# Causal attention with indexer-chosen top-k keys, then routed expert layers

A Trainium2 kernel in raw Bass, and a series of changes to it. Each change is traced through the code, then its result is given.

`schedule` produces one list of steps, and PE, ScalarE, DVE and Pool each walk that list and run only the steps named in their own `run` table. PE makes the indexer logits, scores and weighted values. ScalarE copies logits into a two-slot `keys` buffer and later writes `side`, which marks each key as above, at or below the edge. DVE finds the largest keys with `peak` and `strike` and turns `side` into `masks`, while Pool finishes the keys, scores them per head and splits the row maxima. Within one block, semaphores order the engines: each ring buffer is rewritten only after a count shows that its earlier readers in that block are done. A fast path uses 32 candidate keys per row, and a general path with 128 runs when the `needed` flag is set.

## The inputs

The reference program's inputs, by name, type and shape:

~~~text
L0_attn_x: float32 [2, 1024, 128]
L0_attn_W_Iq: float32 [128, 128]
L0_attn_W_Ik: float32 [128, 128]
L0_attn_W_Iw: float32 [128, 4]
L0_attn_gate_bias: float32 [4]
L0_attn_head_bias: float32 [16]
L0_attn_W_q: float32 [128, 128]
L0_attn_W_k: float32 [128, 128]
L0_attn_W_v: float32 [128, 128]
L0_attn_W_gv: float32 [128, 128]
L0_attn_W_go: float32 [128, 128]
L0_attn_W_o: float32 [128, 128]
L0_attn_variance_ema: float32 []
L0_ffn_router_w: float32 [128, 14]
L0_ffn_w1: float32 [14, 128, 256]
L0_ffn_b1: float32 [14, 256]
L0_ffn_w2: float32 [14, 256, 128]
L0_ffn_b2: float32 [14, 128]
~~~

## The kernel

This version passes the check below. Parts that the changes do not touch are left out, as marked.

~~~python
import math
from contextlib import ExitStack, contextmanager
import numpy as np
import concourse.bass as bass
from concourse import mybir
ALU = mybir.AluOpType
ACT = mybir.ActivationFunctionType
AX = mybir.AxisListType
F32 = mybir.dt.float32
BF16 = mybir.dt.bfloat16
U32 = mybir.dt.uint32
FP8 = mybir.dt.float8e4
B, T, C = 2, 1024, 128
H, HD = 16, 8
IH, DI = 4, 32
HG = H // IH
SINK = 4
K_BASE, K_MIN, K_MAX = 64, 32, 128
E, F = 14, 256
P = 128
TILES = T // P
N = B * TILES
EPS = 1e-5
LOGIT_MIN, LOGIT_MAX = -85.0, 3e38
TAKEN = -2e38
SINK_KEY = 2.0
DROP = -2.0 ** 100
FUTURE = -1e30
MASK_RING, Q_RING, P_RING = 3, 3, 4
PAIRS = [(0, 0), (0, 1), (1, 0), (1, 1), (0, 2), (2, 0)]
ROWS = HD * len(PAIRS)
SHIFT_ROWS = 3
def heads_at_once(i):
    return HG if i < 2 else 2 if i < 4 else 1
def schedule(rounds):
    select = {n if n <= TILES else n + 1: n for n in range(N)}
    score = {n + 1 if n < TILES else n + 2: n for n in range(N)}
    weigh = {t + 1: n for t, n in score.items()}
    end = {t + 2: n for t, n in score.items()}
    ahead = {t - 1: n for t, n in select.items()}
    steps = [("project", 0), ("rotate", 0), ("index", 0), ("gates", 0), ("gate_values", 0),
             ("stack", 0), ("logits", 0, 0), ("logits", 0, 1), ("exp", 0, 0), ("exp", 0, 1)]
    masked = None
    for t in range(max(end) + 1):
        weighed = []
        if t in weigh:
            n = weigh[t]
            weighed = [(n, g, j) for g in range(IH) for j in range(n % TILES + 1)]
        side = {}
        if t in end:
            side[1] = [("normalise", end[t])]
            side[3] = [("turn", end[t])]
            side[5] = [("mix", end[t])]
            side[8] = [("layernorm", end[t])]
        if t in ahead and t >= 0:
            n = ahead[t]
            side.setdefault(0, []).append(("project", n))
            side.setdefault(2, []).append(("rotate", n))
            side.setdefault(4, []).append(("index", n))
            side.setdefault(6, []).append(("gates", n))
            side.setdefault(7, []).append(("gate_values", n))
        if t in select and t and select[t] not in (TILES, TILES + 1):
            steps.append(("stack", select[t]))
        done, last = 0, None
        for g in range(IH):
            u = None
            if t in select:
                u = IH * select[t] + g + 1
            elif t in ahead and g == IH - 1:
                u = IH * ahead[t]
            if u is not None and (not 2 <= u < IH * N or t + 1 not in select and g == IH - 1 and t in select):
                u = None
            group = (select[t], g) if t in select else None
            if masked:
                steps += [("side", *masked, 0), ("side", *masked, 1)]
            if group:
                steps += [("values_of", *group, 0), ("values_of", *group, 1)]
            if u is not None:
                steps.append(("logits", *divmod(u, IH)))
            for r in range(HG):
                at = IH * g + r
                if t in score:
                    per = HG // heads_at_once(score[t] % TILES)
                    if r % (HG // per) == 0:
                        steps.append(("scores", score[t], g, r // (HG // per)))
                quarter = range(rounds * r // HG, rounds * (r + 1) // HG)
                for q in quarter:
                    if group:
                        steps.append(("peak", *group, q))
                    if q == quarter[0] and masked:
                        if r:
                            steps.append(("drop", *masked, r - 1))
                        if r:
                            steps.append(("tie", *masked, r))
                    if group:
                        steps.append(("strike", *group, q) if q < rounds - 1 else ("edge", *group))
                    if q == quarter[0] and masked and not r:
                        steps.append(("tie", *masked, r))
                    if q == quarter[0] and masked:
                        steps.append(("count", *masked, r))
                if masked and r in (1, 2):
                    steps.append(("side", *masked, r + 1))
                if r == 1 and u is not None:
                    steps.append(("exp", *divmod(u, IH)))
                    if u % IH == IH - 1:
                        steps.append(("limits", u // IH))
                if group and r in (1, 2):
                    steps.append(("values_of", *group, r + 1))
                if r == HG - 1:
                    if masked:
                        steps.append(("drop", *masked, r))
                    if group:
                        steps.append(("need", *group))
                    masked = group
                steps += side.get(at, [])
                upto = len(weighed) * (at + 1) // 16
                for step in weighed[done:upto]:
                    steps.append(("weights", *step))
                    if last:
                        steps.append(("values", *last))
                    last = step
                done = upto
        if last:
            steps.append(("values", *last))
            if last[0] == TILES - 1:
                steps += [("stack", TILES), ("stack", TILES + 1)]
        if t in score:
            steps.append(("shift", score[t]))
    return steps
def build(nc, a, out):
    ctx = ExitStack()
    with ctx:
        def sb(name, shape, dt=F32):
            return ctx.enter_context(nc.sbuf_tensor(name, shape, dt))
        def pb(name, shape, dt=F32):
            return ctx.enter_context(nc.psum_tensor(name, shape, dt))
        def sem(name):
            return ctx.enter_context(nc.semaphore(name))
# ... lines 139 to 145 left out
        GW = 3 * P + IH
# ... lines 147 to 163 left out
        k_idx = sb("k_idx", [P, B, T])
        gates = sb("gates", [P, 4, 2 * P + IH])
        values = sb("values", [P, N, H, HD + 1])
        k_rows = sb("k_rows", [P, H, T], BF16)
        k_stack = k_rows[0:ROWS + SHIFT_ROWS, :, :]
        q_stack = sb("q_stack", [ROWS + SHIFT_ROWS, Q_RING, H, P], BF16)
        keys = sb("keys", [P, 2, T])
        soft = sb("soft", [P, 2, T])
        left = sb("left", [P, T])
        V_RING, SIDE_RING = 4, 2
        scored = sb("scored", [P, V_RING, T])
        top = sb("top", [P, K_MAX])
        side = sb("side", [P, SIDE_RING, T], BF16)
        ties = sb("ties", [P, SIDE_RING, T], BF16)
        zero = sb("zero", [P, 1], BF16)
        top_scored = sb("top_scored", [P, HG, K_MAX])
        above = sb("above", [P, HG, K_MAX])
        top_gated = above[:, 0, :]
        edge_value = sb("edge_value", [P, HG])
        places = sb("places", [P, HG])
        masks = sb("masks", [P, MASK_RING * H, T], FP8)
        indexer_gate = sb("indexer_gate", [P, N, IH])
        head_gate = sb("head_gate", [P, H])
# ... lines 187 to 197 left out
        shift_rest = sb("shift_rest", [P, H])
        shift = sb("shift", [P, 2, 3, H], BF16)
        shiftT = sb("shiftT", [3 * H, 2, P], BF16)
        probs = sb("probs", [P, P_RING, HG, P])
# ... lines 202 to 216 left out
        QT = 4
        x1T = keys[:, 0, :].rearrange("p (a t) -> p a t", a=2)
        carved = [0]
        def carve(*shape):
            at, size = carved[0], math.prod(shape)
            carved[0] += size
            part = left[:, at:at + size]
            return part.rearrange("p (t e) -> p t e", e=shape[1]) if len(shape) == 2 else part
# ... lines 225 to 235 left out
        EXACT_STEPS = 8 + 1 + 31 * 17 + 1 + 2 + 8 + 1 + 6 + 1 + 25 + 1 + 25 + 5 + 1
# ... lines 237 to 264 left out
        def where_needed(eng, general):
            if general:
                with eng.If(eng.value_load(needed[0:1, 0:1], min_val=0, max_val=1) > 0):
                    yield
            else:
                yield
        def attention(general):
            tag = "_general" if general else ""
            ROUNDS = (K_MAX if general else K_MIN) // 8
# ... lines 274 to 279 left out
            rope_loaded = [sem(f"rope_loaded{r}" + tag) for r in range(2)]
            stacked = [sem(f"stacked{r}" + tag) for r in range(2)]
            STACK = 16 * 2 * len(PAIRS)
            means_made, spread_made = sem("means_made" + tag), sem("spread_made" + tag)
            clamped, keys_step, keys_scored = sem("clamped" + tag), sem("keys_step" + tag), sem("keys_scored" + tag)
            logits_made, logits_copied, exp_made, keys_made, tanh_made = (
                sem("logits_made" + tag), sem("logits_copied" + tag), sem("exp_made" + tag), sem("keys_made" + tag), sem("tanh_made" + tag))
            top_step, mask_made = sem("top_step" + tag), sem("mask_made" + tag)
            edge_step, sides_made, tie_step = sem("edge_step" + tag), sem("sides_made" + tag), sem("tie_step" + tag)
            EDGE = 8 if general else 5
            EDGE_FOUND = 5 if general else 2
            scores_made, scores_used = sem("scores_made" + tag), sem("scores_used" + tag)
            shift_split, shift_turned, shift_copied = (
                sem("shift_split" + tag), sem("shift_turned" + tag), sem("shift_copied" + tag))
            shift_loaded = [sem(f"shift_loaded{r}" + tag) for r in range(2)]
            w_made, probs_made, values_done = sem("w_made" + tag), sem("probs_made" + tag), sem("values_done" + tag)
            att_used, att_gated, att_turned, att_copied, mixed = (
                sem("att_used" + tag), sem("att_gated" + tag), sem("att_turned" + tag), sem("att_copied" + tag), sem("mixed" + tag))
            norm_step, norm_stats, norm_root, norm_done = (
# ... lines 299 to 302 left out
            def step_of(n, g, j):
                return first_step[n] + g * (n % TILES + 1) + j
# ... lines 305 to 307 left out
            def piece_of(n, g, k):
                return first_piece[n] + g * (HG // heads_at_once(n % TILES)) + k
            steps = schedule(ROUNDS)
            attention_stage = ExitStack()
            block = attention_stage.enter_context(nc.Block())
            WEIGHTS = 16 * 15
            @block.sync
            def _(sp):
                def load_rope(n):
                    i = n % TILES
                    if n >= 2:
                        sp.wait_ge(rot_used, 2 * (n - 1))
                    sp.dma_start(rope[:, n % 2, :, :], a["rope"][:, i, :, :]).then_inc(rope_loaded[n % 2], 16)
                def stack(n):
                    b, i = divmod(n, TILES)
                    sp.wait_ge(rot_parts, 6 * (n + 1))
                    if n >= Q_RING:
                        sp.wait_ge(values_done, first_step[max(n - Q_RING + 1, b * TILES)])
                    for row, (qp, kp) in enumerate(PAIRS):
                        rows = slice(HD * row, HD * (row + 1))
                        sp.dma_start(q_stack[rows, n % Q_RING, :, :],
                                     parts[:, n % 2, qp, 0:P]).then_inc(stacked[n % 2], 16)
                        sp.dma_start(k_stack[rows, :, i * P:(i + 1) * P],
                                     parts[:, n % 2, kp, P:2 * P]).then_inc(stacked[n % 2], 16)
                def shift_rows(n):
                    sp.wait_ge(shift_copied, n + 1)
                    sp.dma_start(q_stack[ROWS:ROWS + SHIFT_ROWS, n % Q_RING, :, :],
                                 shiftT[:, n % 2, :]).then_inc(shift_loaded[n % 2], 16)
# ... lines 336 to 354 left out
            def _(pe):
                misc_free = [None]
                def take_misc(sem_, value):
                    if misc_free[0]:
                        pe.wait_ge(*misc_free[0])
                    misc_free[0] = (sem_, value)
                def project(n):
                    take_misc(xT_copied, n + 1)
                    if n == 0:
                        pe.wait_ge(x_loaded, 16)
                    nc.tensor.transpose(p_misc[:, 0:P], x1[:, n, :], ident[:]).then_inc(xT_made, 1)
                def rotate(n):
                    take_misc(rot_used, 2 * (n + 1))
                    for m in range(4):
                        last = nc.tensor.matmul(p_misc[:, m * P:(m + 1) * P], w_rot[:, m * P:(m + 1) * P],
                                                xT[:, n % 2, :], start=True, stop=True)
                    last.then_inc(rot_made, 1)
                def index(n):
                    take_misc(idx_copied, 2 * (n + 1))
                    for m in range(2):
                        last = nc.tensor.matmul(p_misc[:, m * P:(m + 1) * P], w_idx[:, m * P:(m + 1) * P],
                                                xT[:, n % 2, :], start=True, stop=True)
                    last.then_inc(idx_made, 1)
                def gate_products(n):
                    take_misc(values_made, n + 1)
                    nc.tensor.matmul(p_misc[:, 0:GW], xT[:, n % 2, :], w_gate[:, :],
                                     start=True, stop=True).then_inc(gates_made, 1)
# ... lines 382 to 395 left out
                def scores(n, g, k):
# ... lines 397 to 399 left out
                    if k == 0:
                        pe.wait_ge(stacked[n % 2], STACK * (n // 2 + 1))
                        pe.wait_ge(mask_made, H * n + HG * (g + 1))
                    piece = piece_of(n, g, k)
                    if piece:
# ... lines 405 to 415 left out
                    last.then_inc(scores_made, 1)
                def shift_rows(n):
                    take_misc(shift_copied, n + 1)
                    pe.wait_ge(shift_split, 5 * (n + 1))
                    nc.tensor.transpose(p_misc_b[0:3 * H, 0:P], shift[:, n % 2, :, :].rearrange("p a h -> p (a h)"),
                                        ident_b[:, :]).then_inc(shift_turned, 1)
# ... lines 422 to 437 left out
                def weigh_values(n, g, j):
# ... lines 439 to 445 left out
                    for hh in range(HG):
                        h = HG * g + hh
                        last = nc.tensor.matmul(p_val[:, h * (HD + 1):(h + 1) * (HD + 1)],
                                                probs[:, q % P_RING, hh, :], values[:, b * TILES + j, h, :],
                                                start=g == 0 and j == 0 and hh == 0,
                                                stop=g == IH - 1 and j == i and hh == HG - 1,
                                                skip_group_check=True)
                    last.then_inc(values_done, 1)
                def turn(n):
                    take_misc(att_copied, n + 1)
                    pe.wait_ge(att_gated, n + 1)
                    nc.tensor.transpose(p_misc[:, 0:P], attg[:, :], ident[:, :]).then_inc(att_turned, 1)
                def mix(n):
                    take_misc(norm_step, 4 * n + 1)
                    nc.tensor.matmul(p_misc[:, 0:C], attT[:, :], w_o[:, :], start=True, stop=True).then_inc(mixed, 1)
                pe.wait_ge(const_made, 1)
                pe.wait_ge(loaded, WEIGHTS)
                run = {"project": project, "rotate": rotate, "index": index, "gates": gate_products, "logits": logits,
                       "scores": scores, "shift": shift_rows, "weights": weights, "values": weigh_values, "turn": turn,
                       "mix": mix}
                with where_needed(pe, general):
# ... lines 467 to 470 left out
            def _(act):
                def project(n):
                    act.wait_ge(xT_made, n + 1)
                    nc.scalar.copy(xT[:, n % 2, :], p_misc[:, 0:P]).then_inc(xT_copied, 1)
                def index(n):
                    b, i = divmod(n, TILES)
                    act.wait_ge(idx_made, n + 1)
                    nc.scalar.copy(q_idx[:, n % 2, :], p_misc[:, 0:P]).then_inc(idx_copied, 1)
                    nc.scalar.copy(k_idx[:, b, i * P:(i + 1) * P], p_misc[:, P:2 * P]).then_inc(idx_copied, 1)
                def gate_tanh(n):
                    act.wait_ge(gates_made, n + 1)
                    if n >= 4:
                        act.wait_ge(att_gated, n - 3)
                    nc.scalar.activation(gates[:, n % 4, :], p_misc[:, P:GW], ACT.Tanh, scale=0.5).then_inc(gates_tanh, 1)
                def logits(n, g):
                    length = (n % TILES + 1) * P
                    u = IH * n + g
                    act.wait_ge(logits_made, u + 1)
                    if u >= 2:
                        act.wait_ge(keys_scored, HG * (u - 1))
                    nc.scalar.copy(keys[:, u % 2, 0:length], p_log[:, 0:length]).then_inc(logits_copied, 1)
                    nc.scalar.activation(soft[:, u % 2, 0:length], p_log[:, 0:length], ACT.Tanh, scale=0.5,
                                         bias=half_bias[:, g:g + 1], accum_out=soft_sum[:, u:u + 1]).then_inc(tanh_made, 1)
                def exponentials(n, g):
                    length = (n % TILES + 1) * P
                    u = IH * n + g
                    act.wait_ge(clamped, u + 1)
                    nc.scalar.activation(keys[:, u % 2, 0:length], keys[:, u % 2, 0:length], ACT.Exp, scale=-1.0,
                                         bias=minus_bias[:, g:g + 1]).then_inc(exp_made, 1)
                    if not general:
                        act.wait_ge(means_made, u + 1)
                        nc.scalar.activation(soft[:, u % 2, 0:length], soft[:, u % 2, 0:length], ACT.Square,
                                             bias=neg_mean[:, u:u + 1],
                                             accum_out=soft_spread[:, u:u + 1]).then_inc(spread_made, 1)
                def side_of_edge(n, g, hh):
                    length = (n % TILES + 1) * P
                    u = IH * n + g
                    m = HG * u + hh
                    if hh == 0:
                        act.wait_ge(edge_step, EDGE * u + EDGE_FOUND)
                    act.wait_ge(keys_scored, m + 1)
                    if m >= SIDE_RING:
                        act.wait_ge(mask_made, m - SIDE_RING + 1)
                    edge = edge_value[:, hh:hh + 1] if general else top_scored[:, hh, K_MIN - 1:K_MIN]
                    nc.scalar.activation(side[:, m % SIDE_RING, 0:length], scored[:, m % V_RING, 0:length], ACT.Sign,
                                         scale=-1.0, bias=edge).then_inc(sides_made, 1)
                def shift_rows(n):
                    act.wait_ge(shift_turned, n + 1)
                    if n >= 2:
                        act.wait_ge(shift_loaded[n % 2], 16 * (n // 2))
                    nc.scalar.copy(shiftT[:, n % 2, :], p_misc_b[0:3 * H, 0:P]).then_inc(shift_copied, 1)
                def weights(n, g, j):
                    q = step_of(n, g, j)
                    act.wait_ge(w_made, q + 1)
                    if q >= P_RING:
                        act.wait_ge(values_done, q - P_RING + 1)
                    nc.scalar.activation(probs[:, q % P_RING, :, :], p_w[q % 2][:, :].rearrange("p (h t) -> p h t", h=HG),
                                         ACT.Exp, scale=1.0 / math.sqrt(HD)).then_inc(probs_made, 1)
                def turn(n):
                    act.wait_ge(att_turned, n + 1)
                    nc.scalar.copy(attT[:, :], p_misc[:, 0:P]).then_inc(att_copied, 1)
                act.wait_ge(const_made, 3)
                run = {"project": project, "index": index, "gates": gate_tanh, "logits": logits, "exp": exponentials,
                       "side": side_of_edge, "shift": shift_rows, "weights": weights, "turn": turn}
# ... lines 535 to 539 left out
            def _(pool):
# ... lines 541 to 556 left out
                def gate_half(n):
                    pool.wait_ge(gates_tanh, n + 1)
                    nc.gpsimd.tensor_scalar(gates[:, n % 4, :], gates[:, n % 4, :], 0.5, 0.5,
                                            op0=ALU.mult, op1=ALU.add).then_inc(gates_ready, 1)
                def logits(n, g):
                    length = (n % TILES + 1) * P
                    u = IH * n + g
                    k = keys[:, u % 2, 0:length]
                    pool.wait_ge(logits_copied, u + 1)
                    nc.gpsimd.tensor_scalar(k, k, LOGIT_MAX, LOGIT_MIN, op0=ALU.min, op1=ALU.max).then_inc(clamped, 1)
                    if not general:
                        pool.wait_ge(tanh_made, u + 1)
                        nc.gpsimd.tensor_scalar(neg_mean[:, u:u + 1], soft_sum[:, u:u + 1], -1.0 / T, (T - length) / T,
                                                op0=ALU.mult, op1=ALU.add).then_inc(means_made, 1)
                def exponentials(n, g):
                    length = (n % TILES + 1) * P
                    u = IH * n + g
                    k = keys[:, u % 2, 0:length]
                    pool.wait_ge(exp_made, u + 1)
                    nc.gpsimd.tensor_scalar(k, k, 1.0, -1.0, op0=ALU.add, op1=ALU.mult).then_inc(keys_step, 1)
                    pool.wait_ge(keys_step, 2 * u + 1)
                    nc.gpsimd.tensor_scalar(k, k, 2.0, 1.0, op0=ALU.add, op1=ALU.mult).then_inc(keys_step, 1)
                    pool.wait_ge(keys_step, 2 * u + 2)
                    nc.gpsimd.memset(keys[:, u % 2, 0:SINK], SINK_KEY).then_inc(keys_made, 1)
                def find_spread(n):
# ... lines 582 to 589 left out
                    def link(ins):
                        ins.then_inc(limits_step, 1)
                        count[0] += 1
                        pool.wait_ge(limits_step, count[0])
                    if n == 0:
                        count[0] = 0
                        link(nc.gpsimd.tensor_scalar(spread[:, 0, 0:1], variance_ema[:, :], 1e-6, 3e38,
                                                     op0=ALU.max, op1=ALU.min))
                        link(nc.gpsimd.tensor_tensor(spread[:, 1, 0:1], spread[:, 0, 0:1], minus_one[:, :], ALU.pow))
                        link(nc.gpsimd.tensor_tensor(head_share[:, :], head_gate[:, :], head_gate[:, :], ALU.mult))
# ... lines 600 to 608 left out
                    link(nc.gpsimd.tensor_tensor(
                        limits[:, H * n:H * (n + 1)].rearrange("p (g h) -> p g h", g=IH),
                        head_share[:, :].rearrange("p (g h) -> p g h", g=IH),
                        s2.unsqueeze(2).to_broadcast([P, IH, HG]), ALU.mult))
                def score_keys(n, g, hh):
                    length = (n % TILES + 1) * P
                    m = H * n + HG * g + hh
                    if m == 0:
                        pool.wait_ge(exact_step, EXACT_STEPS)
                    if hh == 0:
                        pool.wait_ge(keys_made, IH * n + g + 1)
                    if m >= V_RING:
                        pool.wait_ge(sides_made, m - V_RING + 1)
                    nc.gpsimd.tensor_scalar(scored[:, m % V_RING, 0:length], keys[:, (IH * n + g) % 2, 0:length],
                                            indexer_gate[:, n, g:g + 1], head_gate[:, HG * g + hh:HG * g + hh + 1],
                                            op0=ALU.mult, op1=ALU.mult).then_inc(keys_scored, 1)
                def shift_rows(n):
                    pool.wait_ge(scores_used, first_piece[n + 1])
                    if n >= 2:
                        pool.wait_ge(shift_turned, n - 1)
                    s = shift[:, n % 2, :, :]
                    m = neg_max[:, n % 2, :]
                    base = 5 * n
                    nc.gpsimd.tensor_copy(s[:, 0, :], m).then_inc(shift_split, 1)
                    pool.wait_ge(shift_split, base + 1)
                    nc.gpsimd.tensor_tensor(shift_rest[:, :], m, s[:, 0, :], ALU.subtract).then_inc(shift_split, 1)
                    pool.wait_ge(shift_split, base + 2)
                    nc.gpsimd.tensor_copy(s[:, 1, :], shift_rest[:, :]).then_inc(shift_split, 1)
                    pool.wait_ge(shift_split, base + 3)
                    nc.gpsimd.tensor_tensor(shift_rest[:, :], shift_rest[:, :], s[:, 1, :], ALU.subtract).then_inc(shift_split, 1)
                    pool.wait_ge(shift_split, base + 4)
                    nc.gpsimd.tensor_copy(s[:, 2, :], shift_rest[:, :]).then_inc(shift_split, 1)
                def normalise(n):
                    pool.wait_ge(att_used, 2 * (n + 1))
                    nc.gpsimd.tensor_tensor(attg[:, :], att[:, :], gates[:, n % 4, P:2 * P], ALU.mult).then_inc(att_gated, 1)
                def layernorm(n):
                    pool.wait_ge(norm_step, 4 * n + 4)
                    nc.gpsimd.tensor_tensor(rstd[:, :], veps[:, :], half[:, 0:1], ALU.pow).then_inc(norm_root, 1)
# ... lines 647 to 659 left out
                    pool.wait_ge(norm_stats, 8)
                    nc.gpsimd.tensor_copy(ident_b[:, :], ident[:, :]).then_inc(const_made, 1)
                    nc.gpsimd.tensor_scalar(drop_b[:, :], ident[:, :], DROP, 0.0, op0=ALU.mult, op1=ALU.add).then_inc(norm_stats, 1)
                    nc.gpsimd.tensor_scalar(future_1[:, :], future[:, :], 1.0 / FUTURE, 0.0, op0=ALU.mult, op1=ALU.add).then_inc(norm_stats, 1)
                    pool.wait_ge(norm_stats, 10)
                    pool.wait_ge(loaded, WEIGHTS)
                    nc.gpsimd.tensor_scalar(half_bias[:, :], gate_bias[:, :], 0.5, 0.0, op0=ALU.mult, op1=ALU.add).then_inc(const_made, 1)
                    nc.gpsimd.tensor_scalar(minus_bias[:, :], gate_bias[:, :], -1.0, 0.0, op0=ALU.mult, op1=ALU.add).then_inc(const_made, 1)
                run = {"rotate": rotate, "gates": gate_half, "logits": logits, "exp": exponentials, "values_of": score_keys, "limits": find_spread,
                       "shift": shift_rows, "normalise": normalise, "layernorm": layernorm}
                with where_needed(pool, general):
                    for step, *w in steps:
                        if step in run:
                            run[step](*w)
            @block.vector
            def _(dve):
                tie_count = [0]
                def rotate(n):
                    dve.wait_ge(rot_made, n + 1)
# ... lines 679 to 684 left out
                            p_misc[:, 2 * m * P:2 * (m + 1) * P].rearrange("p (a t) -> p a t", a=2),
                            rope[:, n % 2, m, :].unsqueeze(1).to_broadcast([P, 2, P]),
                            ALU.mult).then_inc(rot_used, 1)
                def gate_values(n):
                    dve.wait_ge(gates_ready, n + 1)
                    nc.vector.tensor_tensor(values[:, n, :, 0:HD],
                                            p_misc[:, 0:P].rearrange("p (h d) -> p h d", h=H),
                                            gates[:, n % 4, 0:P].rearrange("p (h d) -> p h d", h=H),
                                            ALU.mult).then_inc(values_made, 1)
                TOP = 2 * ROUNDS - 1
                def peak(n, g, r):
                    length = (n % TILES + 1) * P
                    u = IH * n + g
                    if r == 0:
                        dve.wait_ge(keys_made, u + 1)
                        if u:
                            dve.wait_ge(edge_step, EDGE * (u - 1) + 1)
                    else:
                        dve.wait_ge(top_step, TOP * u + 2 * r)
                    nc.vector.max(top[:, 8 * r:8 * r + 8],
                                  left[:, 0:length] if r else keys[:, u % 2, 0:length]).then_inc(top_step, 1)
                def strike(n, g, r):
                    length = (n % TILES + 1) * P
                    u = IH * n + g
                    dve.wait_ge(top_step, TOP * u + 2 * r + 1)
                    nc.vector.match_replace(left[:, 0:length], top[:, 8 * r:8 * r + 8],
                                            left[:, 0:length] if r else keys[:, u % 2, 0:length],
                                            TAKEN).then_inc(top_step, 1)
                def edge(n, g):
                    u = IH * n + g
                    K = 8 * ROUNDS
                    heads = slice(HG * g, HG * (g + 1))
                    ts = top_scored[:, :, 0:K]
                    dve.wait_ge(top_step, TOP * (u + 1))
                    nc.vector.tensor_scalar(top_gated[:, 0:K], top[:, 0:K], indexer_gate[:, n, g:g + 1], None,
                                            op0=ALU.mult).then_inc(edge_step, 1)
# ... lines 721 to 737 left out
                def need(n, g):
                    u = IH * n + g
                    K = 8 * ROUNDS
# ... lines 741 to 743 left out
                    nc.vector.tensor_tensor(above[:, :, 0:K], top_scored[:, :, 0:K], edges.to_broadcast([P, HG, K]),
                                            ALU.is_gt).then_inc(edge_step, 1)
                    dve.wait_ge(edge_step, found + 1)
                    nc.vector.tensor_reduce(places[:, :], above[:, :, 0:K], AX.X, ALU.add).then_inc(edge_step, 1)
                    dve.wait_ge(edge_step, found + 2)
                    if general:
                        nc.vector.scalar_tensor_tensor(places[:, :], limits[:, H * n + HG * g:H * n + HG * (g + 1)], 1.0,
                                                       places[:, :], ALU.mult, ALU.subtract).then_inc(edge_step, 1)
                    else:
                        nc.vector.tensor_scalar(places[:, :], places[:, :], -1.0, float(K_MIN),
                                                op0=ALU.mult, op1=ALU.add).then_inc(edge_step, 1)
                def tie(n, g, hh):
                    length = (n % TILES + 1) * P
                    m = H * n + HG * g + hh
                    dve.wait_ge(sides_made, m + 1)
                    if m >= SIDE_RING:
                        dve.wait_ge(mask_made, m - SIDE_RING + 1)
                    nc.vector.tensor_scalar(ties[:, m % SIDE_RING, 0:length], side[:, m % SIDE_RING, 0:length], 0.0, -1.0,
                                            op0=ALU.is_equal, op1=ALU.mult).then_inc(tie_step, 1)
                    tie_count[0] += 1
                def count_ties(n, g, hh):
                    length = (n % TILES + 1) * P
                    m = H * n + HG * g + hh
                    dve.wait_ge(edge_step, EDGE * (IH * n + g + 1))
                    dve.wait_ge(tie_step, tie_count[0])
                    t_ = ties[:, m % SIDE_RING, 0:length]
                    nc.vector.tensor_tensor_scan(t_, t_, zero[:, 0:1].to_broadcast([P, length]), places[:, hh:hh + 1],
                                                 ALU.add, ALU.add).then_inc(tie_step, 1)
                    tie_count[0] += 1
                def drop(n, g, hh):
                    i = n % TILES
                    length = (i + 1) * P
                    m = H * n + HG * g + hh
                    mask_ = masks[:, (n % MASK_RING) * H + HG * g + hh, 0:length]
                    if n >= MASK_RING and g == 0 and hh == 0:
                        dve.wait_ge(values_done, first_step[n - MASK_RING + 1])
                    dve.wait_ge(tie_step, tie_count[0])
                    made = nc.vector.scalar_tensor_tensor(mask_, side[:, m % SIDE_RING, 0:length], float(T),
                                                          ties[:, m % SIDE_RING, 0:length], ALU.mult, ALU.is_gt,
                                                          saturate=False)
                    if i == 0:
                        made.then_inc(tie_step, 1)
                        tie_count[0] += 1
                        dve.wait_ge(tie_step, tie_count[0])
                        made = nc.vector.tensor_tensor(mask_, mask_, future_1[:, :], ALU.add, saturate=False)
                    made.then_inc(mask_made, 1)
                def exact_gates():
                    count = [0]
                    def link(ins):
                        ins.then_inc(exact_step, 1)
                        count[0] += 1
                        dve.wait_ge(exact_step, count[0])
                    def tt(o, x_, y_, op):
                        link(nc.vector.tensor_tensor(o, x_, y_, op))
                    def ts(o, x_, s1, s2, op0, op1=None):
                        if op1 is None:
                            link(nc.vector.tensor_scalar(o, x_, s1, None, op0=op0))
                        else:
                            link(nc.vector.tensor_scalar(o, x_, s1, s2, op0=op0, op1=op1))
                    def split(high, low, x_, tmp):
                        ts(tmp, x_, 4097.0, None, ALU.mult)
                        tt(low, tmp, x_, ALU.subtract)
                        tt(high, tmp, low, ALU.subtract)
                        tt(low, x_, high, ALU.subtract)
                    def product(p_, e_, tmp, xs, ys):
                        tt(p_, xs[0], ys[0], ALU.mult)
                        tt(tmp, xs[1], ys[1], ALU.mult)
                        tt(e_, tmp, p_, ALU.subtract)
                        tt(tmp, xs[1], ys[2], ALU.mult)
                        tt(e_, e_, tmp, ALU.add)
                        tt(tmp, xs[2], ys[1], ALU.mult)
                        tt(e_, e_, tmp, ALU.add)
                        tt(tmp, xs[2], ys[2], ALU.mult)
                        tt(e_, e_, tmp, ALU.add)
                    def add_once_rounded(s_, p_, e_, t1, t2, t3):
                        tt(t1, s_, p_, ALU.add)
                        tt(t2, t1, s_, ALU.subtract)
                        tt(t3, t1, t2, ALU.subtract)
                        tt(t3, s_, t3, ALU.subtract)
                        tt(t2, p_, t2, ALU.subtract)
                        tt(t3, t3, t2, ALU.add)
                        tt(t3, t3, e_, ALU.add)
                        tt(s_, t1, t3, ALU.add)
# ... lines 827 to 858 left out
                    def fused(s_, x_, y_, hx, lx, hy, ly):
                        split(hx, lx, x_, t1)
                        split(hy, ly, y_, t1)
                        product(p_, e_, t1, (x_, hx, lx), (y_, hy, ly))
                        add_once_rounded(s_, p_, e_, t1, t2, t3)
# ... lines 864 to 874 left out
                def scores(n, g, k):
# ... lines 876 to 886 left out
                    nc.vector.tensor_reduce(neg_max[:, n % 2, h:h + at_once], source, AX.X, ALU.max,
                                            negate=True).then_inc(scores_used, 1)
                def normalise(n):
                    dve.wait_ge(values_done, first_step[n + 1])
                    v = p_val[:, 0:H * (HD + 1)].rearrange("p (h d) -> p h d", h=H)
                    nc.vector.reciprocal(inv_den[:, :].unsqueeze(2), v[:, :, HD:HD + 1]).then_inc(att_used, 1)
                    dve.wait_ge(att_used, 2 * n + 1)
                    if n:
                        dve.wait_ge(att_gated, n)
                    nc.vector.tensor_tensor(att[:, :].rearrange("p (h d) -> p h d", h=H), v[:, :, 0:HD],
                                            inv_den[:, :].unsqueeze(2).to_broadcast([P, H, HD]),
                                            ALU.mult).then_inc(att_used, 1)
                def mix(n):
                    dve.wait_ge(mixed, n + 1)
                    nc.vector.tensor_tensor(res[:, :], p_misc[:, 0:C], x1[:, n, :], ALU.add).then_inc(norm_step, 1)
                    dve.wait_ge(norm_step, 4 * n + 1)
                    nc.vector.bn_stats(stats[:, :], res[:, :]).then_inc(norm_step, 1)
                    dve.wait_ge(norm_step, 4 * n + 2)
                    nc.vector.bn_aggr(mv[:, :], stats[:, :]).then_inc(norm_step, 1)
                    dve.wait_ge(norm_step, 4 * n + 3)
                    nc.vector.tensor_scalar(veps[:, :], mv[:, 1:2], EPS, None, op0=ALU.add).then_inc(norm_step, 1)
                def layernorm(n):
                    dve.wait_ge(norm_root, n + 1)
                    dve.wait_ge(xT_made, n + 1)
                    nc.vector.tensor_scalar(x1[:, n, :], res[:, :], mv[:, 0:1], rstd[:, 0:1],
                                            op0=ALU.subtract, op1=ALU.mult).then_inc(norm_done, 1)
# ... lines 913 to 931 left out
                def link(ins):
                    ins.then_inc(limits_step, 1)
                    count[0] += 1
                    dve.wait_ge(limits_step, count[0])
# ... lines 936 to 947 left out
            def _(pe):
                pe.wait_ge(limits_step, SHARES + 7 * N + 7)
                nc.tensor.transpose(p_misc[0:1, 0:P], limit_max[:, 0:1], ident[:, :]).then_inc(flag_made, 1)
            stage.close()
        SHARES = 4
# ... lines 953 to 955 left out
        QUADS = N // QT
        CH = 2 * E
# ... lines 958 to 972 left out
        R = 8
# ... lines 974 to 1024 left out
        @ffn_block.scalar
        def _(act):
            def head(q):
                act.wait_ge(fx_made, q + 1)
                nc.scalar.copy(x1T[:, q % 2, :], p_xT).then_inc(fx_copied, 1)
                act.wait_ge(route_step, R * q + 4)
                nc.scalar.activation(route_e[:, :, :], route_e[:, :, :], ACT.Exp).then_inc(route_exp, 1)
            def hidden_units(q, c):
                n = CH * q + c
                act.wait_ge(hid_made, n + 1)
                if n >= 3:
                    act.wait_ge(hid_used, n - 2 + (n - 3) // CH)
                nc.scalar.activation(hidden[:, n % 3, :], p_hid[n % 2], ACT.Gelu,
                                     bias=b1[:, c:c + 1]).then_inc(hid_ready, 1)
# ... lines 1039 to 1043 left out
        def _(pool):
            for q in range(QUADS):
                pool.wait_ge(end_step, 12 * q + 8)
                nc.gpsimd.tensor_tensor(rstd4[:, :], veps4[:, :], half[:, 0:QT], ALU.pow).then_inc(end_root, 1)
        @ffn_block.sync
        def _(sp):
            sp.dma_start(w1, a["w1"]).then_inc(w1_loaded, 16)
            sp.dma_start(w2, a["w2"]).then_inc(w2_loaded, 16)
            for q in range(QUADS):
                sp.wait_ge(end_step, 12 * (q + 1))
                sp.dma_start(out[QT * q * P:QT * (q + 1) * P, :].rearrange("(t p) c -> p t c", p=P),
                             done[:, q % 2, :, :]).then_inc(out_done[q % 2], 16)
            for r in range(2):
                sp.wait_ge(out_done[r], 16 * QUADS // 2)
# ... lines 1058 to 1122 left out
_WEIGHTS = ["w_rot", "w_idx", "w_gate", "rope", "gate_bias", "w_o", "router", "b1", "b2", "expert_row",
# ... lines 1124 to 1141 left out
def kernel(**inputs):
# ... lines 1143 to 1176 left out
    for name, array in arrays.items():
        array = np.ascontiguousarray(array)
        feed[f"in_{name}"] = array
        a[name] = nc.dram_tensor(f"in_{name}", array.shape, mybir.dt.from_np(array.dtype), kind="ExternalInput").ap()
    out = nc.dram_tensor("out", (B * T, C), F32, kind="ExternalOutput").ap()
# ... lines 1182 to 1185 left out
~~~

## The check

Each version is built for the chip and then run in the instruction-level simulator with its race detector on. The run must end, and the outputs must be finite and agree with the reference within bounds. A version can fail by a data race (a PSUM bank conflict among them), a semaphore race, a deadlock, NaN or inf, wrong values, a read of memory that it has not written, or a refusal by the build. The simulator fills memory that was never written with NaN and refuses most reads of bytes that still belong to an earlier tile.

## Change 1, to the kernel above

~~~diff
--- before.py
+++ after.py
@@ -40,6 +40,7 @@
     ahead = {t - 1: n for t, n in select.items()}
     steps = [("project", 0), ("rotate", 0), ("index", 0), ("gates", 0), ("gate_values", 0),
              ("stack", 0), ("logits", 0, 0), ("logits", 0, 1), ("exp", 0, 0), ("exp", 0, 1)]
+    SHIFTED = 1
     masked = None
     for t in range(max(end) + 1):
         weighed = []
@@ -71,12 +72,12 @@
             if u is not None and (not 2 <= u < IH * N or t + 1 not in select and g == IH - 1 and t in select):
                 u = None
             group = (select[t], g) if t in select else None
-            if masked:
-                steps += [("side", *masked, 0), ("side", *masked, 1)]
             if group:
                 steps += [("values_of", *group, 0), ("values_of", *group, 1)]
             if u is not None:
                 steps.append(("logits", *divmod(u, IH)))
+            if masked:
+                steps += [("side", *masked, hh) for hh in range(3)]
             for r in range(HG):
                 at = IH * g + r
                 if t in score:
@@ -98,7 +99,7 @@
                         steps.append(("tie", *masked, r))
                     if q == quarter[0] and masked:
                         steps.append(("count", *masked, r))
-                if masked and r in (1, 2):
+                if masked and r == 2:
                     steps.append(("side", *masked, r + 1))
                 if r == 1 and u is not None:
                     steps.append(("exp", *divmod(u, IH)))
@@ -113,7 +114,9 @@
                         steps.append(("need", *group))
                     masked = group
                 steps += side.get(at, [])
-                upto = len(weighed) * (at + 1) // 16
+                if t in weigh and at == 1:
+                    steps.append(("shift", weigh[t]))
+                upto = len(weighed) * max(0, at - SHIFTED) // (H - 1 - SHIFTED)
                 for step in weighed[done:upto]:
                     steps.append(("weights", *step))
                     if last:
@@ -125,7 +128,7 @@
             if last[0] == TILES - 1:
                 steps += [("stack", TILES), ("stack", TILES + 1)]
         if t in score:
-            steps.append(("shift", score[t]))
+            steps.append(("split", score[t]))
     return steps
 def build(nc, a, out):
     ctx = ExitStack()
@@ -170,11 +173,11 @@
         keys = sb("keys", [P, 2, T])
         soft = sb("soft", [P, 2, T])
         left = sb("left", [P, T])
-        V_RING, SIDE_RING = 4, 2
+        V_RING, SIDE_RING, TIE_RING = 4, 3, 2
         scored = sb("scored", [P, V_RING, T])
         top = sb("top", [P, K_MAX])
         side = sb("side", [P, SIDE_RING, T], BF16)
-        ties = sb("ties", [P, SIDE_RING, T], BF16)
+        ties = sb("ties", [P, TIE_RING, T], BF16)
         zero = sb("zero", [P, 1], BF16)
         top_scored = sb("top_scored", [P, HG, K_MAX])
         above = sb("above", [P, HG, K_MAX])
@@ -286,6 +289,7 @@
                 sem("logits_made" + tag), sem("logits_copied" + tag), sem("exp_made" + tag), sem("keys_made" + tag), sem("tanh_made" + tag))
             top_step, mask_made = sem("top_step" + tag), sem("mask_made" + tag)
             edge_step, sides_made, tie_step = sem("edge_step" + tag), sem("sides_made" + tag), sem("tie_step" + tag)
+            TOP = 2 * ROUNDS - 1
             EDGE = 8 if general else 5
             EDGE_FOUND = 5 if general else 2
             scores_made, scores_used = sem("scores_made" + tag), sem("scores_used" + tag)
@@ -487,6 +491,7 @@
                     u = IH * n + g
                     act.wait_ge(logits_made, u + 1)
                     if u >= 2:
+                        act.wait_ge(top_step, TOP * (u - 2) + 2)
                         act.wait_ge(keys_scored, HG * (u - 1))
                     nc.scalar.copy(keys[:, u % 2, 0:length], p_log[:, 0:length]).then_inc(logits_copied, 1)
                     nc.scalar.activation(soft[:, u % 2, 0:length], p_log[:, 0:length], ACT.Tanh, scale=0.5,
@@ -691,7 +696,6 @@
                                             p_misc[:, 0:P].rearrange("p (h d) -> p h d", h=H),
                                             gates[:, n % 4, 0:P].rearrange("p (h d) -> p h d", h=H),
                                             ALU.mult).then_inc(values_made, 1)
-                TOP = 2 * ROUNDS - 1
                 def peak(n, g, r):
                     length = (n % TILES + 1) * P
                     u = IH * n + g
@@ -756,9 +760,9 @@
                     length = (n % TILES + 1) * P
                     m = H * n + HG * g + hh
                     dve.wait_ge(sides_made, m + 1)
-                    if m >= SIDE_RING:
-                        dve.wait_ge(mask_made, m - SIDE_RING + 1)
-                    nc.vector.tensor_scalar(ties[:, m % SIDE_RING, 0:length], side[:, m % SIDE_RING, 0:length], 0.0, -1.0,
+                    if m >= TIE_RING:
+                        dve.wait_ge(mask_made, m - TIE_RING + 1)
+                    nc.vector.tensor_scalar(ties[:, m % TIE_RING, 0:length], side[:, m % SIDE_RING, 0:length], 0.0, -1.0,
                                             op0=ALU.is_equal, op1=ALU.mult).then_inc(tie_step, 1)
                     tie_count[0] += 1
                 def count_ties(n, g, hh):
@@ -766,7 +770,7 @@
                     m = H * n + HG * g + hh
                     dve.wait_ge(edge_step, EDGE * (IH * n + g + 1))
                     dve.wait_ge(tie_step, tie_count[0])
-                    t_ = ties[:, m % SIDE_RING, 0:length]
+                    t_ = ties[:, m % TIE_RING, 0:length]
                     nc.vector.tensor_tensor_scan(t_, t_, zero[:, 0:1].to_broadcast([P, length]), places[:, hh:hh + 1],
                                                  ALU.add, ALU.add).then_inc(tie_step, 1)
                     tie_count[0] += 1
@@ -779,7 +783,7 @@
                         dve.wait_ge(values_done, first_step[n - MASK_RING + 1])
                     dve.wait_ge(tie_step, tie_count[0])
                     made = nc.vector.scalar_tensor_tensor(mask_, side[:, m % SIDE_RING, 0:length], float(T),
-                                                          ties[:, m % SIDE_RING, 0:length], ALU.mult, ALU.is_gt,
+                                                          ties[:, m % TIE_RING, 0:length], ALU.mult, ALU.is_gt,
                                                           saturate=False)
                     if i == 0:
                         made.then_inc(tie_step, 1)
~~~

The change moves `shift` into the weighing slot, emits `split` at the end of the scoring slot, issues three `side` steps after `logits`, gives `ties` its own ring, and adds a `top_step` wait. Two things are to be checked: whether Pool issues `shift_rows` in time for every `shift_split` wait, and whether every read of a `keys` buffer has finished before `logits` rewrites it.

Pool's table still holds `"shift": shift_rows`, so Pool and PE meet in the step `("shift", weigh[t])`. One Pool call makes five increments, which is what `pe.wait_ge(shift_split, 5 * (n + 1))` needs. Pool itself waits on `scores_used`, raised by DVE in the preceding scoring slot, and on `shift_turned` of tile n - 2. Both stand earlier in the list, and no `weights` step comes before `at == 2`.

Logits group u rewrites the `keys` slot of group u - 2. DVE reads that slot in the first `peak` and first `strike` only; later rounds read `left`. A group raises `top_step` by `TOP`, 7 on the fast path, so `TOP * (u - 2) + 2` covers both reads. Pool's four `score_keys` reads per group are covered by `HG * (u - 1)`.

`side` now follows `logits`, and that wait concerns only keys of groups up to u - 2, so Pool's `sides_made` waits are still served. Heads 0 to 2 plus head 3 give four `side` steps, within three slots freed by `mask_made`.

Verdict: it passes the check.

Result: the version passed the check.

## Change 2, on top of change 1

~~~diff
--- before.py
+++ after.py
@@ -72,12 +72,12 @@
             if u is not None and (not 2 <= u < IH * N or t + 1 not in select and g == IH - 1 and t in select):
                 u = None
             group = (select[t], g) if t in select else None
+            if masked:
+                steps += [("side", *masked, 0), ("side", *masked, 1)]
             if group:
                 steps += [("values_of", *group, 0), ("values_of", *group, 1)]
             if u is not None:
                 steps.append(("logits", *divmod(u, IH)))
-            if masked:
-                steps += [("side", *masked, hh) for hh in range(3)]
             for r in range(HG):
                 at = IH * g + r
                 if t in score:
@@ -627,7 +627,7 @@
                     nc.gpsimd.tensor_scalar(scored[:, m % V_RING, 0:length], keys[:, (IH * n + g) % 2, 0:length],
                                             indexer_gate[:, n, g:g + 1], head_gate[:, HG * g + hh:HG * g + hh + 1],
                                             op0=ALU.mult, op1=ALU.mult).then_inc(keys_scored, 1)
-                def shift_rows(n):
+                def split_maxima(n):
                     pool.wait_ge(scores_used, first_piece[n + 1])
                     if n >= 2:
                         pool.wait_ge(shift_turned, n - 1)
@@ -671,7 +671,7 @@
                     nc.gpsimd.tensor_scalar(half_bias[:, :], gate_bias[:, :], 0.5, 0.0, op0=ALU.mult, op1=ALU.add).then_inc(const_made, 1)
                     nc.gpsimd.tensor_scalar(minus_bias[:, :], gate_bias[:, :], -1.0, 0.0, op0=ALU.mult, op1=ALU.add).then_inc(const_made, 1)
                 run = {"rotate": rotate, "gates": gate_half, "logits": logits, "exp": exponentials, "values_of": score_keys, "limits": find_spread,
-                       "shift": shift_rows, "normalise": normalise, "layernorm": layernorm}
+                       "split": split_maxima, "normalise": normalise, "layernorm": layernorm}
                 with where_needed(pool, general):
                     for step, *w in steps:
                         if step in run:
~~~

The change puts two `side` steps back ahead of `values_of` and `logits`, and has Pool run the renamed `split_maxima` at the `split` step. Two things are to be checked: whether `schedule` emits one `side` step per head so that `sides_made` reaches every awaited count, and whether `split_maxima` completes its `shift_split` increments before PE's `shift_rows` needs them.

ScalarE's `side_of_edge` is the writer of `side`, in slot `m % SIDE_RING` with three slots. The restored line issues `("side", *masked, 0), ("side", *masked, 1)`. Inside the `r` loop the guard is still `if masked and r == 2:`, which issues `r + 1`, head 3. The version it starts from took head 2 from the `range(3)` list, now removed. No `side` step names head 2.

For the first group, m equals the head. Heads 0 and 1 fill slots 0 and 1 and bring `sides_made` to 2. DVE's `drop` of head 0 raises `mask_made` to 1, which is what head 3 waits for, so head 3 writes slot 0 and brings `sides_made` to 3. DVE's `tie` for head 2 waits for `m + 1`, also 3. It passes on head 3's increment and reads `side` slot 2, which nothing has written.

`split` closes the scoring slot and PE's `shift` comes in the next, so the second place is ordered. The first `split` comes in slot 1, after this read in slot 0.

Verdict: it reads memory that it has not written, or goes out of bounds.

Result: the version read memory that it had not written, or went out of bounds.

~~~text
RuntimeError: Attempt to read data for sbuf tensor side (id: 40) accessed memory that's uninitialized
~~~

## Change 3, on top of change 1

~~~diff
--- before.py
+++ after.py
@@ -627,7 +627,7 @@
                     nc.gpsimd.tensor_scalar(scored[:, m % V_RING, 0:length], keys[:, (IH * n + g) % 2, 0:length],
                                             indexer_gate[:, n, g:g + 1], head_gate[:, HG * g + hh:HG * g + hh + 1],
                                             op0=ALU.mult, op1=ALU.mult).then_inc(keys_scored, 1)
-                def shift_rows(n):
+                def split_maxima(n):
                     pool.wait_ge(scores_used, first_piece[n + 1])
                     if n >= 2:
                         pool.wait_ge(shift_turned, n - 1)
@@ -671,7 +671,7 @@
                     nc.gpsimd.tensor_scalar(half_bias[:, :], gate_bias[:, :], 0.5, 0.0, op0=ALU.mult, op1=ALU.add).then_inc(const_made, 1)
                     nc.gpsimd.tensor_scalar(minus_bias[:, :], gate_bias[:, :], -1.0, 0.0, op0=ALU.mult, op1=ALU.add).then_inc(const_made, 1)
                 run = {"rotate": rotate, "gates": gate_half, "logits": logits, "exp": exponentials, "values_of": score_keys, "limits": find_spread,
-                       "shift": shift_rows, "normalise": normalise, "layernorm": layernorm}
+                       "split": split_maxima, "normalise": normalise, "layernorm": layernorm}
                 with where_needed(pool, general):
                     for step, *w in steps:
                         if step in run:
~~~

The change renames Pool's `shift_rows` to `split_maxima` and runs it at the `split` step, which closes the scoring slot, instead of at `shift`. Two things are to be checked: whether Pool's waits there on `scores_used` and `shift_turned` are met by work that does not depend on later Pool steps, and whether each `shift` buffer is transposed before `split_maxima` rewrites it.

`steps.append(("split", score[t]))` stands after the loop over `g`, so every `scores` step of that tile precedes it. DVE's `.then_inc(scores_used, 1)` feeds Pool's first wait. PE's scores need `mask_made`, whose `drop` steps and the `values_of` and `side` steps behind them are also earlier in the list: group 3 is dropped in group 0 of the slot after selection, ahead of its scores. The other wait, `pool.wait_ge(shift_turned, n - 1)`, needs PE's `shift` of tile n - 2. That step comes one slot after tile n - 2 was scored, while tile n is scored at least two slots after tile n - 2, and that `shift` depends on the `split` of n - 2. No later Pool step is involved.

`shift` has two buffers, chosen by `n % 2`, so tile n overwrites tile n - 2. PE raises `shift_turned` once per transpose, and a count of n - 1 covers tiles 0 to n - 2. Pool tests it before its first write. In the other direction, five increments per call meet PE's `5 * (n + 1)`.

Verdict: it passes the check.

Result: the version passed the check.

## Change 4, to the kernel above

~~~diff
--- before.py
+++ after.py
@@ -286,6 +286,7 @@
                 sem("logits_made" + tag), sem("logits_copied" + tag), sem("exp_made" + tag), sem("keys_made" + tag), sem("tanh_made" + tag))
             top_step, mask_made = sem("top_step" + tag), sem("mask_made" + tag)
             edge_step, sides_made, tie_step = sem("edge_step" + tag), sem("sides_made" + tag), sem("tie_step" + tag)
+            TOP = 2 * ROUNDS - 1
             EDGE = 8 if general else 5
             EDGE_FOUND = 5 if general else 2
             scores_made, scores_used = sem("scores_made" + tag), sem("scores_used" + tag)
@@ -487,6 +488,7 @@
                     u = IH * n + g
                     act.wait_ge(logits_made, u + 1)
                     if u >= 2:
+                        act.wait_ge(top_step, TOP * (u - 2) + 2)
                         act.wait_ge(keys_scored, HG * (u - 1))
                     nc.scalar.copy(keys[:, u % 2, 0:length], p_log[:, 0:length]).then_inc(logits_copied, 1)
                     nc.scalar.activation(soft[:, u % 2, 0:length], p_log[:, 0:length], ACT.Tanh, scale=0.5,
~~~

The change defines `TOP` at the level of `attention` and makes ScalarE's `logits` wait on `top_step` before it rewrites a `keys` buffer. Two things are to be checked: whether DVE can reach `TOP * (u - 2) + 2` without needing the `logits` that waits for it, and whether the outer `TOP` agrees with the one still assigned in the vector block for both values of `general`.

`logits` for group u, from u = 2 on, waits for `TOP * (u - 2) + 2`. DVE supplies that count with the first `peak` and first `strike` of group u - 2. Those need `keys_made` at u - 1 and `edge_step` from group u - 3, none of which uses group u. In the list, group u - 2 is searched in an earlier pass of the `g` loop than the one that emits `logits` for u. Groups 0 and 1 come from the opening steps and skip the wait. At u = 2 the count is 2, reached by group 0 alone.

The outer `TOP = 2 * ROUNDS - 1` and the one in the vector block read the same `ROUNDS`. With `general` false, `ROUNDS` is 4 and both are 7; with it true, 16 and 31. `schedule` emits a `strike` only for `q < rounds - 1`, so DVE makes 4 + 3 or 16 + 15 increments per group, the same totals. The inner name is local to the vector function, and ScalarE's `logits` resolves the outer one, assigned before the blocks.

Verdict: it passes the check.

Result: the version passed the check.
